# A change to a kernel

A Trainium2 kernel in raw Bass. Each change is traced through the code before it is run; then its result is given, and at the end why.

## The kernel

This version passes the check below. Parts that the changes do not touch are left out, as marked.

~~~python
from contextlib import ExitStack
import concourse.bass as bass
from concourse import mybir
ALU = mybir.AluOpType
ACT = mybir.ActivationFunctionType
AX_X = mybir.AxisListType.X
F32 = mybir.dt.float32
I32 = mybir.dt.int32
U32 = mybir.dt.uint32
P = 128
FMAX = 3.4028234663852886e38
EPS = 1e-5
ROUND = 12582912.0
class Area:
    def __init__(self, mem, lo, hi):
        self.mem, self.at, self.hi = mem, lo, hi
    def take(self, *shape, parts=P, dt=F32):
        n = 1
        for s in shape:
            n *= s
        assert self.at + n <= self.hi, (self.at, n, self.hi)
        ap = self.mem[0:parts, self.at:self.at + n]
        self.at += n + n % 2
        if dt is not F32:
            ap = ap.bitcast(dt)
        if len(shape) > 1:
            names = [f"d{i}" for i in range(len(shape))]
            sizes = {k: v for k, v in zip(names[1:], shape[1:])}
            ap = ap.rearrange(f"p ({' '.join(names)}) -> p {' '.join(names)}", **sizes)
        return ap
class Steps:
    def __init__(self, eng, sem, base=0):
        self.eng, self.sem, self.base, self.n = eng, sem, base, 0
    def mark(self, ins):
        ins.then_inc(self.sem, 1)
        self.n += 1
        return self.n
    def wait(self, n=None):
        self.eng.wait_ge(self.sem, self.base + (self.n if n is None else n))
# ... lines 40 to 46 left out
def after(i, g, b, n=1):
    return i + n, g + (b + n) // 2, (b + n) % 2
def gnn_moe_kernel(nc, x, dst, edge_attr, u, gW1, gb1, gW2, gb2, gate_w, gate_b,
                   ew1, eb1, ew2, eb2, gamma, beta, out):
    N, D = x.shape
    E, EF = edge_attr.shape
    GF = u.shape[1]
    HID = gW1.shape[1]
    NX, _, FF = ew1.shape
    NT = 125
    TILES = N // NT
    MACROS = TILES // 2
    M = 2 * NT
    DC, HC, FC = D // P, HID // P, FF // P
    T = 80
    PIECES = E // T
    CHUNKS = -(-PIECES // P)
    FULL = CHUNKS - 1
    LASTP = PIECES - FULL * P
    PAD = P - LASTP
    SLOTS = CHUNKS * P
    CUTS = [(n * T // 4, (n + 1) * T // 4) for n in range(4)]
    LEVEL = 1
    LEVELS = CHUNKS // LEVEL
    ROWE = 2 * T
    ROWS = E // ROWE
    ST = 5
    GROUPS = TILES // ST
    RING = 2 * ST
    LATE = TILES - 4 * ST
    SLOT_TILES = (2 * N - NX) // P + NX
    EW = DC * FF + FC * D
# ... lines 79 to 102 stand in the diff
    sum_q = s_sum.rearrange("(q t) f -> q t f", t=T)
    max_q = s_max.rearrange("(q t) f -> q t f", t=T)
    with ExitStack() as ctx:
# ... lines 106 to 115 stand in the diff
        ones = k.take(P)
        zeros = k.take(P)
        numbers = k.take(P)
        b1col = k.take(HC)
        cbias = k.take(HC)
        b2bc = k.take(2, D, parts=NT)
        gammabc = k.take(D, parts=NT)
        betabc = k.take(D, parts=NT)
        gwt = k.take(DC, NX)
        gbbc = k.take(NX, parts=NT)
        eb1c = k.take(NX, FC)
        epsc = k.take(1)
# ... lines 128 to 134 stand in the diff
        wsel = k.take(2, TILES, parts=NT)
        IX = k.take(TILES, 2, parts=NT, dt=U32)
        rowU = k.take(TILES, parts=NT, dt=U32)
        mean1, dev_1, rstd_1, nmr_1 = (k.take(2, parts=NT) for _ in range(4))
# ... lines 139 to 141 left out
        code = k.take(2, TILES, parts=NT)
        fromU, intoU = (k.take(SLOT_TILES, dt=U32) for _ in range(2))
        slotf, second = (k.take(SLOT_TILES) for _ in range(2))
# ... lines 145 to 148 left out
        rstd_2, nmr_2 = (k.take(TILES, parts=NT) for _ in range(2))
        mvc = [k.take(CB, 2, parts=NT) for _ in range(2)]
        statc = [k.take(CB, 6, parts=NT) for _ in range(2)]
        sdc = [k.take(CB, parts=NT) for _ in range(2)]
        rsc = [k.take(CB, parts=NT) for _ in range(2)]
        nmc = [k.take(CB, parts=NT) for _ in range(2)]
        a = Area(mem, KEPT, A1)
        Eb = [a.take(T, EF) for _ in range(2)]
        Sb = a.take(T, EF)
        wexp = mem[:, ROUTE_END:ROUTE_END + NX * EW].rearrange("p (e w) -> p e w", e=NX)
        wexp1 = wexp[:, :, 0:DC * FF].rearrange("p e (c f) -> p e c f", c=DC)
        wexp2 = wexp[:, :, DC * FF:EW].rearrange("p e (c d) -> p e c d", c=FC)
        X2T_AT = ROUTE_END
        EARLY = (A1 - ROUTE_END) // EW
        a = Area(mem, A1, TOTAL)
        W_AT = a.at
        W1x = a.take(DC, HID)
# ... lines 166 to 172 stand in the diff
        GC = [a.take(2, 2 * EF, parts=NT) for _ in range(2)]
        IXn = [a.take(2, 2, parts=NT, dt=U32) for _ in range(2)]
        CS = [a.take(2, EF, parts=NT) for _ in range(2)]
        diff, take_c, take_p = (a.take(2, EF, parts=NT) for _ in range(3))
        RAW = [a.take(2, 2, EF, parts=NT) for _ in range(2)]
        NB = [a.take(2, 3, EF, parts=NT) for _ in range(2)]
# ... lines 179 to 187 stand in the diff
        Dst = a.take(CHUNKS, T, dt=I32)
        L = a.take(CHUNKS * P, parts=64)
        CT = [a.take(3, P, parts=64) for _ in range(2)]
        CR = [a.take(2, EF) for _ in range(2)]
        a = Area(mem, WORK + 8 * D, WORK_END)
        headf = a.take(CHUNKS)
        diag = a.take(SLOTS)
        HS = a.take(SLOTS, parts=64)
        junk = [a.take(ROWS, parts=NT) for _ in range(2)]
        rowjunk = [a.take(ROWE, parts=NT) for _ in range(2)]
        SR = a.take(RING, ROWE, parts=NT, dt=I32)
# ... lines 199 to 203 left out
        a = Area(mem, KEPT, X2T_AT)
# ... lines 205 to 213 left out
        a = Area(mem, one_hot, X2T_AT)
        tcmp = a.take(SLOT_TILES, NX, parts=1)
        tsum = a.take(SLOT_TILES, parts=1)
        a = Area(mem, KEPT, ROUTE_END)
        XG = [a.take(D) for _ in range(2)]
        XgT = [a.take(DC, P) for _ in range(2)]
        w1now = [a.take(DC, FF) for _ in range(2)]
# ... lines 221 to 229 stand in the diff
            return ps[0:parts, n * 512 + lo:n * 512 + hi]
        keep = [bank(7, b * 2 * T, (b * 2 + 1) * T) for b in range(2)]
        bound = [bank(7, (b * 2 + 1) * T, (b * 2 + 2) * T) for b in range(2)]
# ... lines 233 to 238 left out
        starts_ready, ends_got, index_ready = sem("starts_ready"), sem("ends_got"), sem("index_ready")
# ... lines 240 to 253 left out
        xr_got = [sem(f"xr_got{i}") for i in range(2)]
        residual_ready, x1_ready = sem("residual_ready"), sem("x1_ready")
# ... lines 256 to 258 left out
        x1_st, x2_st = sem("x1_rows_stored"), sem("x2_rows_stored")
# ... lines 260 to 265 left out
        xt_psum, xt_ready, h1_psum, w1_staged = sem("xt_psum"), sem("xt_ready"), sem("h1_psum"), sem("w1_staged")
        h2_ready, y_psum, y_ready = sem("h2_ready"), sem("y_psum"), sem("y_ready")
        yo_stored = [sem(f"expert_rows_stored{i}") for i in range(2)]
        fx_got = [sem(f"final_x1_got{i}") for i in range(DEEP)]
        fy_got = [sem(f"final_y_got{i}") for i in range(DEEP)]
        f_x2, f_step, f_read, f_var, f_sd, f_stat, f_norm, f_scaled, f_beta, f_out = (sem(f"final_{n}") for n in ("x2", "step", "y_read", "var", "sd", "stat", "norm", "scaled", "beta", "out"))
        out_stored = [sem(f"out_stored{i}") for i in range(2)]
        dve_free = sem("dve_done_with_route")
        passed = sem("waits_passed")
        def hold(eng, sem, value):
            eng.wait_ge(sem, value)
            eng.sem_inc(passed, 1)
        def row(ap, parts):
            return ap.rearrange("(o n) -> o n", o=1).to_broadcast([parts, ap.shape[0]])
        def spread(ap, axis, n):
            shape = list(ap.shape)
            shape.insert(axis, n)
            return ap.unsqueeze(axis).to_broadcast(shape)
        block = ctx.enter_context(nc.Block())
        @block.sync
        def _(sp):
            sp.dma_start(Dst[:, 1:CHUNKS, :], dst_rows[LASTP:PIECES, :].rearrange("(s p) t -> p s t", p=P)).then_inc(ld_dst, 16)
            sp.dma_start(Dst[PAD:P, 0, :], dst_rows[0:LASTP, :]).then_inc(ld_dst, 16)
            sp.dma_start(Dst[0:PAD, 0, :], dst_rows[0:PAD, :]).then_inc(ld_dst, 16)
            def load_edges(b, lo, first=0):
                for t0, t1 in CUTS:
                    sp.dma_start(Eb[b][first:P, t0:t1, :], edges_q[bass.ds(lo, P - first), t0:t1, :]).then_inc(e_got[b], 16)
            load_edges(0, PIECES - P)
            load_edges(1, PIECES - 2 * P)
            def weight(dst_ap, src):
                sp.dma_start(dst_ap, src).then_inc(ld_w, 16)
            weight(W1x, gW1[0:D, :].rearrange("(c p) h -> p c h", p=P))
            weight(W1a, gW1[D:D + 3 * EF, :].rearrange("(s f) h -> f s h", f=EF))
            weight(W2, gW2.rearrange("(c p) d -> p c d", p=P))
            weight(b2bc, spread(row(gb2, NT), 1, 2))
            weight(betabc, row(beta, NT))
# ... lines 302 to 304 left out
            def edge_chunk(s, g, b):
                sp.wait_ge(sum_scanned, s + 1)
                for t0, t1 in CUTS:
                    sp.dma_start(sum_q[bass.ds(s * P, P), t0:t1, :], Sb[:, t0:t1, :]).then_inc(st_sum, 16)
                sp.wait_ge(max_scanned, s + 1)
                for t0, t1 in CUTS:
                    sp.dma_start(max_q[bass.ds(s * P, P), t0:t1, :], Eb[b][:, t0:t1, :]).then_inc(st_max[b], 16)
                sp.wait_ge(carry_ready, s + 1)
                sp.dma_start(carry[bass.ds(s * P, P)], CR[b].rearrange("p s f -> p (s f)")).then_inc(st_car[b], 16)
# ... lines 314 to 321 stand in the diff
                sp.sem_inc(chunk_done, 1)
                if isinstance(s, int) and s + 2 == FULL:
                    load_edges(b, 0, PAD)
                elif not isinstance(s, int) or s + 2 < FULL:
                    load_edges(b, PIECES - 3 * P - s * P)
            edge_chunk(0, 0, 0)
            edge_chunk(1, 0, 1)
            in_pairs(sp, CHUNKS, edge_chunk, ahead=4, first=2)
            def expert_weights(e):
                sp.dma_start(wexp1[:, bass.ds(e, 1)], ew1[bass.ds(e, 1)].rearrange("e (c p) f -> p e c f", p=P)).then_inc(w_loaded, 16)
                sp.dma_start(wexp2[:, bass.ds(e, 1)], ew2[bass.ds(e, 1)].rearrange("e (c p) d -> p e c d", p=P)).then_inc(w_loaded, 16)
            for e in range(EARLY):
                expert_weights(e)
            sp.wait_ge(logits, MACROS + 1)
            sp.wait_ge(x2_st, (MACROS + 1) * 16)
            sp.wait_ge(x1_st, (MACROS + 1) * 16)
            with sp.Fori(EARLY, NX) as e:
                expert_weights(e)
            sp.wait_ge(dve_free, 1)
            sp.dma_start(eb2bc, eb2.rearrange("(o e) d -> o e d", o=1).to_broadcast([P, NX, D])).then_inc(eb2_loaded, 16)
            def load_x1(n):
                m0, m1 = BATCHES[n]
                sp.dma_start(FX1[n % DEEP][:, 0:2 * (m1 - m0)].rearrange("p (i a) d -> p i a d", a=2), batch_rows(x1_d, m0, m1)).then_inc(fx_got[n % DEEP], 16)
            def load_y(n):
# ... lines 346 to 352 stand in the diff
            sp.wait_ge(yo_stored[1], SLOT_TILES // 2 * 16)
            for n in range(DEEP):
                load_y(n)
            for n, (m0, m1) in enumerate(BATCHES):
                if n + DEEP < len(BATCHES):
                    sp.wait_ge(f_read, n + 1)
                    load_y(n + DEEP)
                    sp.wait_ge(f_x2, n + 1)
# ... lines 361 to 369 stand in the diff
            st.mark(pool.memset(ident, 0.0))
            st.mark(pool.memset(upper, 1.0))
            st.mark(pool.memset(ones, 1.0))
            st.mark(pool.memset(zeros, 0.0))
            st.mark(pool.memset(epsc, EPS))
            st.mark(pool.memset(rpow, -0.5))
            st.mark(pool.iota(slot_no, pattern=[[P, SLOT_TILES]], base=0, channel_multiplier=1,
                              allow_small_or_imprecise_dtypes=True))
# ... lines 378 to 386 stand in the diff
                               pattern=[[-1, P]], channel_multiplier=1)
            pool.affine_select(out=upper, in_=upper, compare_op=ALU.is_gt, fill=0.0, base=0,
                               pattern=[[1, NT]], channel_multiplier=-1).then_inc(consts, 1)
            pool.tensor_scalar(below, node, 0.5, None, ALU.subtract).then_inc(below_ready, 1)
            for n in range(GROUPS):
                lo, hi = TILES - (n + 1) * ST, TILES - n * ST
                pool.wait_ge(rows_ready, n + 1)
                for j in range(lo, hi):
                    slot = n * ST + j - lo
                    if slot >= RING:
                        pool.wait_ge(row_counted, slot - RING + 1)
                    pool.indirect_dma_start(out=SR[:, slot % RING, :], out_offset=None, in_=dst2,
                                            in_offset=bass.IndirectOffsetOnAxis(rowU[:, j:j + 1], 0)).then_inc(row_got[slot % RING], 16)
            pool.wait_ge(index_ready, 1)
            def gather(i, g, b):
                level = pool.value_load(gatei[0:1, bass.ds(MACROS - 1 - i, 1)], min_val=1, max_val=LEVELS)
                hold(pool, turned, i + 1)
                pool.tensor_copy(IXn[b], IX[:, bass.ds(2 * (MACROS - 1 - i), 2), :]).then_inc(ix_copied, 1)
                pool.wait_ge(ix_copied, i + 1)
                hold(pool, chunk_done, level * LEVEL)
                for lv in range(1, LEVELS + 1):
                    edges, pieces = lv * LEVEL * P * T, lv * LEVEL * P
# ... lines 409 to 425 left out
            def norm1(i):
                s2 = Steps(pool, norm1_step, i * 2)
                hold(pool, moments1_step, i * 4 + 4)
                s2.mark(pool.tensor_scalar(dev_1, dev_1, 1.0 / D, EPS, ALU.mult, ALU.add))
                s2.wait()
                s2.mark(pool.tensor_tensor(rstd_1, dev_1, rpow, ALU.pow))
                s2.wait()
                pool.tensor_tensor(nmr_1, mean1, rstd_1, ALU.mult).then_inc(rstd1_ready, 1)
            def add_rows(i):
                pool.wait_ge(g_out, i + 2)
                pool.wait_ge(residual_ready, 2 * i + 2)
                pool.tensor_tensor(GO, GO, RES, ALU.add).then_inc(x1_ready, 1)
            def norm2(i):
                s2 = Steps(pool, norm2_step, i * 2)
                hold(pool, moments2_step, i * 4 + 4)
                s2.mark(pool.tensor_scalar(dev_2, dev_2, 1.0 / D, EPS, ALU.mult, ALU.add))
                hold(pool, norm2_step, i * 2 + 1)
                at = bass.ds(2 * (MACROS - 1 - i), 2)
                s2.mark(pool.tensor_tensor(rstd_2[:, at], dev_2, rpow, ALU.pow))
                hold(pool, norm2_step, i * 2 + 2)
                pool.tensor_tensor(nmr_2[:, at], mean2, rstd_2[:, at], ALU.mult).then_inc(rstd2_ready, 1)
            def residual(i, g, b):
                if not isinstance(i, int) or i:
# ... lines 449 to 455 stand in the diff
                more = not isinstance(i, int) or i + 1 < MACROS
                norm = not isinstance(i, int) or i >= 1
                if norm:
# ... lines 459 to 480 left out
            pool.wait_ge(x2_st, (MACROS + 1) * 16)
            pool.wait_ge(slots_ready, 1)
            pool.wait_ge(dve_free, 1)
            def next_from(i, g, b):
                if not isinstance(i, int) or i >= 2:
                    hold(pool, xg_got[b], g * 16)
                pool.tensor_copy(slot_now[b], fromU[:, bass.ds(i, 1)]).then_inc(slot_copied, 1)
            def next_into(i, g, b):
                if not isinstance(i, int) or i >= 2:
                    hold(pool, yo_stored[b], g * 16)
                pool.tensor_copy(into_now[b], intoU[:, bass.ds(i, 1)]).then_inc(into_copied, 1)
            def slot_rows(i, g, b):
                hold(pool, xt_psum, i + 1)
                hold(pool, slot_copied, i + 1)
                pool.indirect_dma_start(out=XG[b], out_offset=None, in_=x2_d,
                                        in_offset=bass.IndirectOffsetOnAxis(slot_now[b], 0)).then_inc(xg_got[b], 16)
            def expert_rows(i, g, b):
                hold(pool, y_ready, i + 3)
                hold(pool, into_copied, i + 1)
                pool.indirect_dma_start(out=ya_d, out_offset=bass.IndirectOffsetOnAxis(into_now[b], 0), in_=YO[b], in_offset=None).then_inc(yo_stored[b], 16)
# ... lines 501 to 514 left out
            slots_step(1, 0, 1)
            in_pairs(pool, SLOT_TILES, slots_step, ahead=5, first=2)
            def add_beta(n):
                a = 2 * (BATCHES[n][1] - BATCHES[n][0])
# ... lines 519 to 525 stand in the diff
                pool.tensor_tensor(FN[n % 2][:, 0:a], FN[n % 2][:, 0:a], spread(gammabc, 1, a), ALU.mult).then_inc(f_scaled, 1)
            pool.wait_ge(yo_stored[0], (SLOT_TILES - SLOT_TILES // 2) * 16)
            pool.wait_ge(yo_stored[1], SLOT_TILES // 2 * 16)
            add_beta(0)
            add_beta(1)
            for n in range(len(BATCHES)):
                times_gamma(n)
                if n + 2 < len(BATCHES):
                    add_beta(n + 2)
        @block.scalar
        def _(act):
            def param(dst_ap, src, slow=False):
                act.dma_start(dst_ap, src, allow_slow_non_contiguous=slow).then_inc(ld_par, 16)
            param(b1row, gb1.rearrange("(c p) -> c p", p=P))
            param(urow, u[0:1, :])
# ... lines 541 to 547 stand in the diff
                for j in range(TILES - (n + 1) * ST, TILES - n * ST):
                    at = n * ST + j - (TILES - (n + 1) * ST)
                    if at >= 2:
                        act.wait_ge(heads_counted, at - 1)
                    act.activation(junk[at % 2], ps[0:NT, PAD:SLOTS:2], ACT.Sign, bias=below[:, j:j + 1], scale=-1.0,
                                   accum_out=heads_seen[:, j:j + 1]).then_inc(heads_counted, 1)
            def count_row(n):
                for j in range(TILES - (n + 1) * ST, TILES - n * ST):
                    at = n * ST + j - (TILES - (n + 1) * ST)
# ... lines 557 to 559 left out
                    act.activation(rowjunk[at % 2], SR[:, at % RING, :], ACT.Sign, bias=below[:, j:j + 1], scale=-1.0,
                                   accum_out=rows_seen[:, j:j + 1]).then_inc(row_counted, 1)
            def pick_rows(n):
                lo, hi = TILES - (n + 1) * ST, TILES - n * ST
                act.wait_ge(heads_counted, (n + 1) * ST)
                act.activation(rowf[:, lo:hi], heads_seen[:, lo:hi], ACT.Relu, bias=rowbias, scale=0.5).then_inc(row_step, 1)
                act.wait_ge(row_step, n + 1)
                act.activation(rowU[:, lo:hi], rowf[:, lo:hi], ACT.Identity).then_inc(rows_ready, 1)
# ... lines 568 to 573 left out
            act.activation(HS, ps[0:64, 0:SLOTS], ACT.Identity).then_inc(heads_copied, 1)
            act.wait_ge(u_psum, 1)
            act.activation(u0, bank(4, HC, HC + 1, GF), ACT.Identity).then_inc(u_ready, 1)
# ... lines 577 to 580 left out
            act.activation(cbias, bank(4, 0, HC), ACT.Identity).then_inc(cbias_ready, 1)
            act.wait_ge(eb1_psum, 1)
            act.activation(eb1c.rearrange("p e c -> p (e c)"), bank(3, 0, NX * FC), ACT.Identity).then_inc(eb1_ready, 1)
# ... lines 584 to 589 left out
            def carry_in(i, g, b):
                act.wait_ge(gathered[b], (g + 1) * 6 * 16)
                for a in range(2):
                    act.activation(CS[b][:, a, :], GC[b][:, a, 0:EF], ACT.Identity, scale=cp[:, bass.ds(2 * (MACROS - 1 - i) + a, 1)])
                hold(act, diffed, i + 1)
                for a in range(2):
                    act.activation(take_p[:, a, :], diff[:, a, :], ACT.Sign, scale=cp[:, bass.ds(2 * (MACROS - 1 - i) + a, 1)]).then_inc(pick_step, 1)
# ... lines 597 to 599 left out
                act.activation(take_p, take_c, ACT.Identity, bias=ones[0:NT, 0:1], scale=-1.0).then_inc(carried, 1)
            def moments1(i, g, b, part):
                s2 = Steps(act, moments1_step, i * 4)
                if part == 0:
                    act.wait_ge(xr_got[b], (g + 1) * 16)
# ... lines 605 to 619 stand in the diff
                    j = bass.ds(2 * (MACROS - 1 - i) + a, 1)
                    act.activation(NB[b][:, a, 0:2, :], RAW[b][:, a, :, :], ACT.Identity, scale=has[:, j])
# ... lines 622 to 628 stand in the diff
                act.activation(XT[b], bank(0, 0, DC * M).rearrange("p (c n) -> p c n", c=DC), ACT.Identity)
                act.activation(AT[b][:, 0:2, :], bank(1, 0, 2 * M, EF).rearrange("p (s n) -> p s n", s=2), ACT.Identity)
                act.activation(AT[b][:, 2, :], bank(2, 0, M, EF), ACT.Identity).then_inc(turned_out, 1)
            def relu(i, g, hc):
# ... lines 633 to 635 left out
                act.activation(H[:, hc, :], bank(3 + hc % 2, 0, M), ACT.Relu, bias=cbias[:, hc:hc + 1]).then_inc(h_ready, 1)
            def moments2(i, part):
                s2 = Steps(act, moments2_step, i * 4)
                if part == 0:
# ... lines 640 to 642 left out
                    for a in range(2):
                        s2.mark(act.activation(dropped2, GO[:, a, :], ACT.Identity, scale=-1.0 / D, accum_out=mean2[:, a:a + 1]))
                        s2.wait()
                else:
                    s2.n = 2
                    for a in range(2):
                        s2.mark(act.activation(dropped2, GO[:, a, :], ACT.Square, bias=mean2[:, a:a + 1], accum_out=dev_2[:, a:a + 1]))
                        s2.wait()
            def write_x2(i):
                act.wait_ge(rstd2_ready, i + 1)
                act.wait_ge(x2_turned, i + 1)
                hold(act, x2_st, (i + 1) * 16)
                for a in range(2):
                    ins = act.activation(X2now[:, a, :], GO[:, a, :], ACT.Identity, bias=nmr_2[:, bass.ds(2 * (MACROS - 1 - i) + a, 1)],
                                         scale=rstd_2[:, bass.ds(2 * (MACROS - 1 - i) + a, 1)])
# ... lines 658 to 667 stand in the diff
                act.activation(x2T, bank(6, 0, DC * M).rearrange("p (c n) -> p c n", c=DC), ACT.Identity).then_inc(x2_out, 1)
            def take_logits(r):
                act.wait_ge(logits, r + 2)
                act.activation(Lo[:, bass.ds(2 * (MACROS - 1 - r), 2), :], bank(6, 0, 2 * NX, NT).rearrange("p (a e) -> p a e", a=2),
                               ACT.Identity).then_inc(logits_out, 1)
            def take_g(i, g, b):
                act.wait_ge(g_psum, i + 2)
                act.wait_ge(x1_st, (i + 1) * 16)
                for a in range(2):
                    ins = act.activation(GO[:, a, :], bank(5, a * D, (a + 1) * D, NT), ACT.Identity)
                ins.then_inc(g_out, 1)
            def gnn_step(i, g, b):
# ... lines 680 to 682 left out
                for hc in range(HC):
# ... lines 684 to 696 left out
                    if hc == 4 and (not isinstance(i, int) or i + 2 < MACROS):
                        act.wait_ge(residual_ready, 2 * i + 2)
# ... lines 699 to 726 left out
            def expert_relu(i, g, b):
                e = act.value_load(texp[0:1, bass.ds(i, 1)], min_val=0, max_val=NX - 1)
                act.wait_ge(h1_psum, i + 1)
                act.wait_ge(y_psum, i + 1)
                for c in range(FC):
                    ins = act.activation(hT[b][:, c, :], bank(2 + b, c * P, (c + 1) * P), ACT.Relu,
                                         bias=eb1c[:, bass.ds(e, 1), c])
                ins.then_inc(h2_ready, 1)
            in_pairs(act, SLOT_TILES, expert_relu)
            def normed_again(n):
                m0, m1 = BATCHES[n]
                act.wait_ge(fx_got[n % DEEP], (n // DEEP + 1) * 16)
                if n >= 2:
# ... lines 740 to 746 stand in the diff
                act.wait_ge(f_var, n + 1)
                act.activation(sdc[n % 2][:, 0:tiles], mvc[n % 2][:, 0:tiles, 1], ACT.Sqrt, bias=epsc[0:NT]).then_inc(f_sd, 1)
            def last_norm(n):
                m0, m1 = BATCHES[n]
# ... lines 751 to 753 left out
                for a in range(2 * (m1 - m0)):
                    ins = act.activation(FN[n % 2][:, a, :], FS[n % 2][:, a, :], ACT.Identity, bias=nmc[n % 2][:, a:a + 1], scale=rsc[n % 2][:, a:a + 1])
# ... lines 756 to 759 left out
            for n in range(len(BATCHES)):
                if n + 1 < len(BATCHES):
# ... lines 762 to 765 left out
        def _(pe):
# ... lines 767 to 850 left out
            for kk in range(2):
                def place(n, g, b, kk=kk):
                    pe.wait_ge(oh_ready, n + 1 + kk * (TILES // OB))
# ... lines 854 to 857 left out
            pe.matmul(slots, zeros[0:NT, 0:P], ones[0:NT, 0:SLOT_TILES], start=False, stop=True).then_inc(slots_psum, 1)
# ... lines 859 to 878 left out
            def expert2(i, g, b):
# ... lines 880 to 882 left out
                for c in range(FC):
                    ins = pe.matmul(bank(6 + b, 0, D), hT[b][:, c, :], w(c * D, D), start=(c == 0), stop=(c == FC - 1))
# ... lines 885 to 896 left out
        def _(dve):
            dve.sem_inc(st_sum, 16 * len(CUTS))
            st = Steps(dve, dve_setup)
            def op(ins, then=None):
                st.mark(ins)
                st.wait()
            dve.wait_ge(ld_dst, 3 * 16)
            op(dve.tensor_copy(headf, Dst[:, :, 0]))
            dve.wait_ge(consts, 1)
            dve.tensor_tensor(diag.rearrange("p (c n) -> p c n", n=P), spread(ident, 1, CHUNKS), spread(headf, 2, P), ALU.mult).then_inc(diag_ready, 1)
            def link_heads():
                op(dve.memset(L[:, 0:1], 0.0))
# ... lines 909 to 912 left out
            for b in range(2):
                st.mark(dve.memset(keep[b], 0.0))
            st.wait()
            op(dve.memset(CT[1][0:32], 0.0))
            op(dve.memset(CT[1][32:64], -FMAX))
            def edges(s, g, b):
                now = bass.ds(CHUNKS - 1 - s, 1)
# ... lines 920 to 923 left out
                m1 = Steps(dve, mask_step, s * 3)
                m1.mark(dve.tensor_tensor(keep[b][:, 0:T - 1], Dst[:, now, 0:T - 1].rearrange("p o t -> p (o t)"),
                                          Dst[:, now, 1:T].rearrange("p o t -> p (o t)"), ALU.is_equal))
                m1.wait()
                m1.mark(dve.tensor_scalar(bound[b], keep[b], 2.0, -1.0, ALU.mult, ALU.add))
                m1.wait()
                m1.mark(dve.tensor_scalar(bound[b], bound[b], FMAX, None, ALU.mult))
                m1.wait()
# ... lines 932 to 944 left out
                for n, rows in enumerate((Sb, Eb[b])):
                    for q in range(4):
                        s1.mark(dve.transpose(CT[b][32 * n:32 * n + 32, :, 32 * q:32 * q + 32],
                                              rows[32 * q:32 * q + 32, 0, :].rearrange("p (b c) -> p b c", b=3)))
                s1.wait()
                for n, (mask, o0, o1) in enumerate(((L[0:32], ALU.mult, ALU.add), (L[32:64], ALU.min, ALU.max))):
                    for r in range(3):
                        s1.mark(dve.tensor_tensor_scan(out=CT[b][32 * n:32 * n + 32, r, ::-1], data0=mask[:, bass.ds(s * P, P)], data1=CT[b][32 * n:32 * n + 32, r, ::-1],
                                                       initial=CT[1 - b][32 * n:32 * n + 32, r, 0:1], op0=o0, op1=o1))
                s1.wait()
                for n in range(2):
                    for q in range(4):
                        s1.mark(dve.transpose(CR[b][32 * q:32 * q + 32, n, :].rearrange("p (b c) -> p b c", b=3),
                                              CT[b][32 * n:32 * n + 32, :, 32 * q:32 * q + 32]))
                s1.wait()
                assert s1.n == 22
# ... lines 961 to 966 left out
            def index(lo, hi, part):
                c = slice(lo, hi)
                m = slice(lo // 2, hi // 2)
# ... lines 970 to 975 stand in the diff
                op(dve.scalar_tensor_tensor(out=tA[:, c], in0=tC[:, c], scalar=-2.0 * P * T, in1=tA[:, c], op0=ALU.mult, op1=ALU.add))
                op(dve.tensor_scalar(IX[:, c, 0], tA[:, c], float(T * (PAD + FULL * P)), None, ALU.add))
                op(dve.tensor_scalar(gatei[:, m], tC[0:1, lo:hi:2], -1.0, float(CHUNKS), ALU.mult, ALU.add))
                op(dve.tensor_scalar(tB[:, c], tB[:, c], 1.0, None, ALU.add))
                op(dve.tensor_scalar(cp[:, c], tB[:, c], float(T), None, ALU.mult))
                op(dve.tensor_scalar(tB[:, c], tB[:, c], float(PIECES - 1), None, ALU.min))
                floors(tC[:, c], tB[:, c], P, PAD)
# ... lines 983 to 988 stand in the diff
                op(dve.tensor_scalar(tA[:, c], tA[:, c], 1.0, None, ALU.max))
                op(dve.reciprocal(tB[:, c], tA[:, c]))
# ... lines 991 to 997 stand in the diff
            index(0, LATE, 2)
            in_pairs(dve, CHUNKS, edges, first=2)
            def each_tile(v):
                return spread(v, 1, TILES)
            def each_expert(v):
                return spread(v, 2, NX)
            dve.wait_ge(chunk_done, CHUNKS)
            for e in range(NX):
                st.mark(dve.memset(ioe[:, :, e:e + 1], float(NX - e)))
            st.mark(dve.memset(keepm, 1.0))
            st.wait()
# ... lines 1009 to 1042 left out
            op(dve.tensor_tensor(incl, incl, spread(eE, 2, TILES), ALU.add))
            for kk, O in enumerate((Oa, Ob)):
                op(dve.tensor_tensor(Rk, O, incl.rearrange("p e j -> p j e"), ALU.mult))
                op(dve.tensor_reduce(loq[:, kk, :], Rk, AX_X, ALU.add))
# ... lines 1047 to 1050 left out
            op(dve.scalar_tensor_tensor(out=loq.rearrange(flat2), in0=hiq.rearrange(flat2), scalar=-float(P), in1=loq.rearrange(flat2), op0=ALU.mult, op1=ALU.add))
            for kk in range(2):
                def hi_rows(n, g, b, kk=kk):
                    dve.wait_ge(hot_used, n + 1 + kk * (TILES // OB))
                    dve.tensor_tensor(OL[b], spread(numbers[0:NT], 1, OB), spread(loq[:, kk, bass.ds(n * OB, OB)], 2, P), ALU.is_equal)
                    for m in range(OB):
                        j = bass.ds(n * OB + m, 1)
                        ins = dve.scalar_tensor_tensor(out=OH[b][:, m, :], in0=numbers[0:NT, 0:SLOT_TILES], scalar=hiq[:, kk, j],
                                                       in1=code[:, kk, j].to_broadcast([NT, SLOT_TILES]), op0=ALU.is_equal, op1=ALU.mult)
                    ins.then_inc(oh_ready, 1)
                in_pairs(dve, TILES // OB, hi_rows)
            dve.wait_ge(slots_psum, 1)
# ... lines 1063 to 1069 stand in the diff
            op(dve.tensor_scalar(tB, v0[:, 1, :], 1.0, None, ALU.add))
            op(dve.reciprocal(wsel[:, 0, :], tB))
            op(dve.tensor_tensor(wsel[:, 1, :], wsel[:, 0, :], v0[:, 1, :], ALU.mult))
            dve.sem_inc(dve_free, 1)
# ... lines 1074 to 1076 left out
            def stage_w1(i, g, b):
                e = dve.value_load(texp[0:1, bass.ds(i, 1)], min_val=0, max_val=NX - 1)
                if not isinstance(i, int) or i >= 2:
                    dve.wait_ge(h1_psum, i - 1)
                dve.tensor_copy(w1now[b].rearrange("p c f -> p (c f)"), wexp[:, bass.ds(e, 1), 0:DC * FF].rearrange("p o w -> p (o w)")).then_inc(w1_staged, 1)
            def take_y(i, g, b):
                e = dve.value_load(texp[0:1, bass.ds(i, 1)], min_val=0, max_val=NX - 1)
# ... lines 1084 to 1086 left out
                dve.tensor_tensor(YO[b], bank(6 + b, 0, D), eb2bc[:, bass.ds(e, 1), :].rearrange("p o d -> p (o d)"), ALU.add).then_inc(y_ready, 1)
# ... lines 1088 to 1101 left out
            def add_expert(n, kk):
                m0, m1 = BATCHES[n]
                b = n % 2
                if kk == 0:
                    dve.wait_ge(f_x2, n + 1)
                    dve.wait_ge(fy_got[n % DEEP], (n // DEEP + 1) * 32)
                elif n >= 2:
# ... lines 1109 to 1115 stand in the diff
                    dve.sem_inc(f_read, 1)
            def moments(n):
                b, tiles = n % 2, 2 * (BATCHES[n][1] - BATCHES[n][0])
                for a in range(tiles):
                    f1.mark(dve.bn_stats(statc[b][:, a, :], FS[b][:, a, :]))
                f1.wait()
                for a in range(tiles):
                    f1.mark(dve.bn_aggr(mvc[b][:, a, :], statc[b][:, a, :]))
                f1.wait()
                dve.sem_inc(f_var, 1)
            def scale_shift(n):
                b, tiles = n % 2, 2 * (BATCHES[n][1] - BATCHES[n][0])
                dve.wait_ge(f_sd, n + 1)
                f1.mark(dve.reciprocal(rsc[b][:, 0:tiles], sdc[b][:, 0:tiles]))
                f1.wait()
                dve.scalar_tensor_tensor(out=nmc[b][:, 0:tiles], in0=mvc[b][:, 0:tiles, 0], scalar=-1.0, in1=rsc[b][:, 0:tiles],
                                         op0=ALU.mult, op1=ALU.mult).then_inc(f_stat, 1)
            def finish(n):
                tiles = 2 * (BATCHES[n][1] - BATCHES[n][0])
# ... lines 1135 to 1141 stand in the diff
            add_expert(0, 1)
            moments(0)
            for n in range(len(BATCHES)):
                if n + 1 < len(BATCHES):
                    add_expert(n + 1, 0)
                scale_shift(n)
                if n + 1 < len(BATCHES):
# ... lines 1149 to 1172 left out
~~~

## The check

Each version is built for the chip and then run in the instruction-level simulator with its race detector on. The run must end, and the outputs must be finite and agree with the reference within bounds. A version can fail by a data race, a semaphore race, a deadlock, NaN or inf, wrong values, a read of memory that it has not written, or a refusal by the build. The simulator fills memory that was never written with NaN and refuses most reads of bytes that still belong to an earlier tile.

## Change 1, to the kernel above

~~~diff
--- before.py
+++ after.py
@@ -79,24 +79,26 @@
     OB = 5
     EJ = NX * TILES
     KEYS = 8192
+    PADDED = MACROS * 2 * P
+    SPREAD = P - 16
     BATCHES = [(0, 1)] + [(m, m + 2) for m in range(1, MACROS - 2, 2)] + [(MACROS - 2, MACROS - 1), (MACROS - 1, MACROS)]
     CB = 4
     DEEP = 4
     HID_U = D + 3 * EF
     LINKS = [(lo, min(lo + 512, SLOTS)) for lo in range(0, SLOTS, 512)]
-    assert TILES * NT == N and PIECES * T == E and ROWS * ROWE == E and TILES % ST == 0 and PAD % 2 == 0 and N <= KEYS
+    assert TILES * NT == N and PIECES * T == E and ROWS * ROWE == E and TILES % ST == 0 and PAD % 2 == 0 and PADDED <= KEYS
     s_sum = nc.dram_tensor("run_sum", [SLOTS * T, EF], F32).ap()
     s_max = nc.dram_tensor("run_max", [SLOTS * T, EF], F32).ap()
     carry = nc.dram_tensor("piece_carry", [SLOTS, 2 * EF], F32).ap()
-    x2_d = nc.dram_tensor("x2_normed", [N, D], F32).ap()
-    x1_d = nc.dram_tensor("x1_rows", [N, D], F32).ap()
+    x2_d = nc.dram_tensor("x2_normed", [PADDED, D], F32).ap()
+    x1_d = nc.dram_tensor("x1_rows", [PADDED, D], F32).ap()
     ya_d = nc.dram_tensor("expert_rows", [2 * KEYS + SLOT_TILES * P, D], F32).ap()
-    def by_macro(t):
-        return t.rearrange("(i a p) d -> i p a d", a=2, p=NT)
     def by_pair(t):
-        return t.rearrange("(i p a) d -> i p a d", a=2, p=NT)
+        return t.rearrange("(i p a) d -> i p a d", a=2, p=P)
     def batch_rows(t, m0, m1):
-        return t[m0 * M:m1 * M].rearrange("(i p a) d -> p i a d", a=2, p=NT)
+        return by_pair(t)[m0:m1].rearrange("i p a d -> p i a d")
+    def node_rows_of(m):
+        return x[bass.ds(m * M, 2 * P)].rearrange("(p a) d -> p a d", a=2)
     dst2 = dst.rearrange("(r c) -> r c", c=ROWE)
     dst_rows = dst.rearrange("(q t) -> q t", t=T)
     edges_q = edge_attr.rearrange("(q t) f -> q t f", t=T)
@@ -106,10 +108,10 @@
         def sem(name):
             return ctx.enter_context(nc.semaphore(name))
         TOTAL = 53200
-        KEPT = 5700
+        KEPT = 5760
         mem = ctx.enter_context(nc.sbuf_tensor("mem", [P, TOTAL], F32))
         A1 = KEPT + 3 * T * EF
-        ROUTE_END = 18700
+        ROUTE_END = 18760
         k = Area(mem, 0, KEPT)
         ident = k.take(P)
         upper = k.take(NT, parts=NT)
@@ -128,7 +130,8 @@
         node = k.take(TILES, parts=NT)
         below = k.take(TILES, parts=NT)
         heads_seen, rows_seen, rowf, endn, has, cp, rch, tA, tB, tC = (k.take(TILES, parts=NT) for _ in range(10))
-        startn = k.take(TILES + 1, parts=NT)
+        startn = k.take(TILES + 2, parts=NT)
+        nextn = k.take(TILES, parts=NT)
         rowbias = k.take(1, parts=NT)
         rpow = k.take(2, parts=NT)
         slot_no = k.take(SLOT_TILES)
@@ -166,7 +169,7 @@
         W1a = a.take(3, HID, parts=EF)
         W2 = a.take(HC, D)
         WORK = a.at
-        XR = [a.take(2, D, parts=NT) for _ in range(2)]
+        XR = [a.take(2, D) for _ in range(2)]
         XN = [a.take(2, D, parts=NT) for _ in range(2)]
         GM = [a.take(2, EF, parts=NT) for _ in range(2)]
         GS = [a.take(2, EF, parts=NT) for _ in range(2)]
@@ -179,9 +182,11 @@
         XT = [a.take(DC, M) for _ in range(2)]
         AT = [a.take(3, M, parts=EF) for _ in range(2)]
         H = a.take(HC, M)
-        GO = a.take(2, D, parts=NT)
+        GOp = a.take(2, D)
+        GO = GOp[0:NT]
         RES = a.take(2, D, parts=NT)
-        X2now = a.take(2, D, parts=NT)
+        X2p = a.take(2, D)
+        X2now = X2p[0:NT]
         x2T = a.take(DC, M)
         dropped2 = a.take(D, parts=NT)
         WORK_END = a.at
@@ -221,9 +226,9 @@
         hT = [a.take(FC, P) for _ in range(2)]
         YO = [a.take(D) for _ in range(2)]
         eb2bc = a.take(NX, D)
-        FX1 = [a.take(CB, D, parts=NT) for _ in range(DEEP)]
+        FX1 = [a.take(CB, D) for _ in range(DEEP)]
         a = Area(mem, ROUTE_END, TOTAL)
-        FY = [[a.take(CB, D, parts=NT) for _ in range(2)] for _ in range(DEEP)]
+        FY = [[a.take(CB, D) for _ in range(2)] for _ in range(DEEP)]
         FX2, FT, FS, FN, FB, FO = ([a.take(CB, D, parts=NT) for _ in range(2)] for _ in range(6))
         ps = ctx.enter_context(nc.psum_tensor("ps", [P, 8 * 512], F32))
         def bank(n, lo=0, hi=512, parts=P):
@@ -314,8 +319,8 @@
                 if isinstance(s, int) and s < 2:
                     lo, hi = ((LATE, TILES), (0, LATE))[s]
                     sp.wait_ge(starts_ready, s + 1)
-                    sp.dma_start(endn[0:NT - 1, lo:hi], startn[1:NT, lo:hi]).then_inc(ends_got, 16)
-                    sp.dma_start(endn[NT - 1:NT, lo:hi], startn[0:1, lo + 1:hi + 1]).then_inc(ends_got, 16)
+                    sp.dma_start(nextn[0:NT - 1, lo:hi], startn[1:NT, lo:hi]).then_inc(ends_got, 16)
+                    sp.dma_start(nextn[NT - 1:NT, lo:hi], startn[0:1, lo + 2:hi + 2]).then_inc(ends_got, 16)
                 sp.wait_ge(st_sum, (s + 2) * 16 * len(CUTS))
                 sp.wait_ge(st_max[b], (g + 1) * 16 * len(CUTS))
                 sp.wait_ge(st_car[b], (g + 1) * 16)
@@ -346,7 +351,7 @@
                 m0, m1 = BATCHES[n]
                 for kk in range(2):
                     sp.dma_start(FY[n % DEEP][kk][:, 0:2 * (m1 - m0)].rearrange("p (i a) d -> p i a d", a=2),
-                                 batch_rows(ya_d[kk * KEYS:kk * KEYS + N], m0, m1)).then_inc(fy_got[n % DEEP], 16)
+                                 batch_rows(ya_d[kk * KEYS:kk * KEYS + PADDED], m0, m1)).then_inc(fy_got[n % DEEP], 16)
             for n in range(DEEP):
                 load_x1(n)
             sp.wait_ge(yo_stored[0], (SLOT_TILES - SLOT_TILES // 2) * 16)
@@ -361,9 +366,12 @@
                     sp.wait_ge(f_beta, n + 1)
                     load_x1(n + DEEP)
                 sp.wait_ge(f_out, n + 1)
-                sp.dma_start(out[m0 * M:m1 * M].rearrange("(a p) d -> p a d", p=NT), FO[n % 2][:, 0:2 * (m1 - m0)]).then_inc(out_stored[n % 2], 16)
+                rows = out[m0 * M:m1 * M].rearrange("(i p a) d -> p i a d", a=2, p=NT)
+                done = FO[n % 2][:, 0:2 * (m1 - m0)].rearrange("p (i a) d -> p i a d", a=2)
+                sp.dma_start(rows[0:SPREAD], done[0:SPREAD]).then_inc(out_stored[n % 2], 16)
+                sp.dma_start(rows[SPREAD:NT], done[SPREAD:NT]).then_inc(out_stored[n % 2], 16)
             for b in range(2):
-                sp.wait_ge(out_stored[b], (len(BATCHES) + 1 - b) // 2 * 16)
+                sp.wait_ge(out_stored[b], (len(BATCHES) + 1 - b) // 2 * 32)
         @block.gpsimd
         def _(pool):
             st = Steps(pool, consts_step)
@@ -378,9 +386,9 @@
             st.mark(pool.memset(rowbias, 0.5 * ROWS - 1.0))
             st.mark(pool.iota(numbers, pattern=[[1, P]], base=0, channel_multiplier=0,
                               allow_small_or_imprecise_dtypes=True))
-            st.mark(pool.iota(node, pattern=[[NT, TILES]], base=0, channel_multiplier=1,
+            st.mark(pool.iota(node, pattern=[[M, MACROS], [1, 2]], base=0, channel_multiplier=2,
                               allow_small_or_imprecise_dtypes=True))
-            st.mark(pool.iota(code, pattern=[[KEYS, 2], [M, MACROS], [1, 2]], base=-2 * KEYS, channel_multiplier=2,
+            st.mark(pool.iota(code, pattern=[[KEYS, 2], [2 * P, MACROS], [1, 2]], base=-2 * KEYS, channel_multiplier=2,
                               allow_small_or_imprecise_dtypes=True))
             st.wait()
             pool.affine_select(out=ident, in_=ident, compare_op=ALU.not_equal, fill=1.0, base=0,
@@ -449,7 +457,7 @@
                     pool.wait_ge(x1_ready, i)
                 pool.wait_ge(xr_got[b], (g + 1) * 16)
                 pool.wait_ge(node_rows, i + 1)
-                pool.tensor_tensor(RES, XN[b], XR[b], ALU.add).then_inc(residual_ready, 1)
+                pool.tensor_tensor(RES, XN[b], XR[b][0:NT], ALU.add).then_inc(residual_ready, 1)
                 pool.wait_ge(residual_ready, 2 * i + 1)
                 pool.tensor_tensor(RES, RES, b2bc, ALU.add).then_inc(residual_ready, 1)
             def rows_step(i, g, b):
@@ -519,7 +527,7 @@
                 pool.wait_ge(fx_got[n % DEEP], (n // DEEP + 1) * 16)
                 if n >= 2:
                     pool.wait_ge(f_out, n - 1)
-                pool.tensor_tensor(FB[n % 2][:, 0:a], FX1[n % DEEP][:, 0:a], spread(betabc, 1, a), ALU.add).then_inc(f_beta, 1)
+                pool.tensor_tensor(FB[n % 2][:, 0:a], FX1[n % DEEP][0:NT, 0:a], spread(betabc, 1, a), ALU.add).then_inc(f_beta, 1)
             def times_gamma(n):
                 a = 2 * (BATCHES[n][1] - BATCHES[n][0])
                 pool.wait_ge(f_norm, n + 1)
@@ -541,7 +549,8 @@
             param(W1u, gW1[HID_U:HID_U + GF, :])
             param(eb1row, eb1.rearrange("e (c p) -> (e c) p", p=P))
             for b in range(2):
-                act.dma_start(XR[b], by_macro(x)[MACROS - 1 - b:MACROS - b]).then_inc(xr_got[b], 16)
+                rows = NT if b == 0 else P
+                act.dma_start(XR[b][0:rows], x[N - M * (b + 1):N - M * (b + 1) + 2 * rows].rearrange("(p a) d -> p a d", a=2)).then_inc(xr_got[b], 16)
             for sm in (x1_st, x2_st):
                 act.sem_inc(sm, 16)
             def count_heads(n):
@@ -605,15 +614,15 @@
                     if not isinstance(i, int) or i:
                         act.wait_ge(rstd1_ready, i)
                     for a in range(2):
-                        s2.mark(act.activation(dropped2, XR[b][:, a, :], ACT.Identity, scale=-1.0 / D, accum_out=mean1[:, a:a + 1]))
+                        s2.mark(act.activation(dropped2, XR[b][0:NT, a, :], ACT.Identity, scale=-1.0 / D, accum_out=mean1[:, a:a + 1]))
                         s2.wait()
                 else:
                     s2.n = 2
                     for a in range(2):
-                        s2.mark(act.activation(dropped2, XR[b][:, a, :], ACT.Square, bias=mean1[:, a:a + 1], accum_out=dev_1[:, a:a + 1]))
+                        s2.mark(act.activation(dropped2, XR[b][0:NT, a, :], ACT.Square, bias=mean1[:, a:a + 1], accum_out=dev_1[:, a:a + 1]))
                         s2.wait()
             def load_x(i, b):
-                act.dma_start(XR[b], by_macro(x)[bass.ds(MACROS - 1 - i, 1)]).then_inc(xr_got[b], 16)
+                act.dma_start(XR[b], node_rows_of(MACROS - 1 - i)).then_inc(xr_got[b], 16)
             def mask_rows(i, g, b):
                 act.wait_ge(joined, i + 2)
                 for a in range(2):
@@ -622,7 +631,7 @@
                     act.activation(NB[b][:, a, 2, :], RAW[b][:, a, 0, :], ACT.Identity, scale=rch[:, j])
                 act.wait_ge(rstd1_ready, i + 1)
                 for a in range(2):
-                    ins = act.activation(XN[b][:, a, :], XR[b][:, a, :], ACT.Identity, bias=nmr_1[:, a:a + 1], scale=rstd_1[:, a:a + 1])
+                    ins = act.activation(XN[b][:, a, :], XR[b][0:NT, a, :], ACT.Identity, bias=nmr_1[:, a:a + 1], scale=rstd_1[:, a:a + 1])
                 ins.then_inc(node_rows, 1)
             def take_turned(i, g, b):
                 act.wait_ge(turned, i + 3)
@@ -658,10 +667,10 @@
                 ins.then_inc(x2_rows, 1)
             def store_x1(i):
                 act.wait_ge(x1_ready, i + 1)
-                act.dma_start(by_pair(x1_d)[bass.ds(MACROS - 1 - i, 1)], GO).then_inc(x1_st, 16)
+                act.dma_start(by_pair(x1_d)[bass.ds(MACROS - 1 - i, 1)], GOp).then_inc(x1_st, 16)
             def store_x2(i):
                 act.wait_ge(x2_rows, i + 1)
-                act.dma_start(by_pair(x2_d)[bass.ds(MACROS - 1 - i, 1)], X2now).then_inc(x2_st, 16)
+                act.dma_start(by_pair(x2_d)[bass.ds(MACROS - 1 - i, 1)], X2p).then_inc(x2_st, 16)
             def take_x2(r):
                 act.wait_ge(x2_turned, r + 2)
                 act.wait_ge(logits, r + 1)
@@ -740,7 +749,7 @@
                     act.wait_ge(f_read, n - 1)
                 for a in range(2 * (m1 - m0)):
                     j = 2 * m0 + a
-                    ins = act.activation(FX2[n % 2][:, a, :], FX1[n % DEEP][:, a, :], ACT.Identity, bias=nmr_2[:, j:j + 1], scale=rstd_2[:, j:j + 1])
+                    ins = act.activation(FX2[n % 2][:, a, :], FX1[n % DEEP][0:NT, a, :], ACT.Identity, bias=nmr_2[:, j:j + 1], scale=rstd_2[:, j:j + 1])
                 ins.then_inc(f_x2, 1)
             def deviation(n):
                 tiles = 2 * (BATCHES[n][1] - BATCHES[n][0])
@@ -970,6 +979,7 @@
                 op(dve.tensor_scalar(startn[:, c], rowf[:, c], float(ROWE), 0.5 * ROWE, ALU.mult, ALU.add))
                 op(dve.scalar_tensor_tensor(out=startn[:, c], in0=rows_seen[:, c], scalar=0.5, in1=startn[:, c], op0=ALU.mult, op1=ALU.add))
                 dve.sem_inc(starts_ready, 1)
+                op(dve.tensor_copy(endn[:, lo:hi:2], startn[:, lo + 1:hi:2]))
                 op(dve.tensor_scalar(tA[:, c], startn[:, c], float(E - 1), None, ALU.min))
                 floors(tB[:, c], tA[:, c], T, 0)
                 floors(tC[:, c], tB[:, c], P, PAD)
@@ -983,6 +993,7 @@
                 op(dve.scalar_tensor_tensor(out=tB[:, c], in0=tC[:, c], scalar=-2.0 * P, in1=tB[:, c], op0=ALU.mult, op1=ALU.add))
                 op(dve.tensor_scalar(IX[:, c, 1], tB[:, c], float(PAD + FULL * P), None, ALU.add))
                 dve.wait_ge(ends_got, part * 32)
+                op(dve.tensor_copy(endn[:, lo + 1:hi:2], nextn[:, lo:hi:2]))
                 op(dve.tensor_tensor(cp[:, c], cp[:, c], endn[:, c], ALU.is_lt))
                 op(dve.tensor_tensor(tA[:, c], endn[:, c], startn[:, c], ALU.subtract))
                 op(dve.tensor_scalar(has[:, c], tA[:, c], 1.0, None, ALU.min))
@@ -991,7 +1002,7 @@
                 op(dve.tensor_tensor(rch[:, c], tB[:, c], has[:, c], ALU.mult))
                 dve.sem_inc(index_ready, 1)
             dve.wait_ge(row_counted, TILES - LATE)
-            op(dve.memset(startn[:, TILES:TILES + 1], float(E)))
+            op(dve.memset(startn[:, TILES:TILES + 2], float(E)))
             index(LATE, TILES, 1)
             edges(1, 0, 1)
             dve.wait_ge(row_counted, TILES)
@@ -1063,7 +1074,7 @@
             op(dve.tensor_scalar(slotf, bank(0, 0, SLOT_TILES), float(2 * KEYS), None, ALU.add))
             op(dve.tensor_scalar(second, slotf, float(KEYS), None, ALU.is_ge))
             op(dve.scalar_tensor_tensor(out=second, in0=second, scalar=-float(KEYS), in1=slotf, op0=ALU.mult, op1=ALU.add))
-            op(dve.tensor_scalar(fromU, second, float(N - 1), None, ALU.min))
+            op(dve.tensor_scalar(fromU, second, float(PADDED - 2 * P + M - 1), None, ALU.min))
             op(dve.scalar_tensor_tensor(out=second, in0=slotf, scalar=float(2 * KEYS), in1=slot_no, op0=ALU.is_ge, op1=ALU.mult))
             dve.tensor_tensor(intoU, slotf, second, ALU.add).then_inc(slots_ready, 1)
             dve.wait_ge(e_gap, 1)
@@ -1109,7 +1120,7 @@
                     dve.wait_ge(f_norm, n - 1)
                 before, after_ = ((FX2[b], FT[b]), (FT[b], FS[b]))[kk]
                 for a in range(2 * (m1 - m0)):
-                    f1.mark(dve.scalar_tensor_tensor(out=after_[:, a, :], in0=FY[n % DEEP][kk][:, a, :], scalar=wsel[:, kk, 2 * m0 + a:2 * m0 + a + 1],
+                    f1.mark(dve.scalar_tensor_tensor(out=after_[:, a, :], in0=FY[n % DEEP][kk][0:NT, a, :], scalar=wsel[:, kk, 2 * m0 + a:2 * m0 + a + 1],
                                                      in1=before[:, a, :], op0=ALU.mult, op1=ALU.add))
                 f1.wait()
                 if kk == 1:
@@ -1135,7 +1146,7 @@
                 dve.wait_ge(f_scaled, n + 1)
                 dve.wait_ge(f_beta, n + 1)
                 if n >= 2:
-                    dve.wait_ge(out_stored[n % 2], n // 2 * 16)
+                    dve.wait_ge(out_stored[n % 2], n // 2 * 32)
                 dve.tensor_tensor(FO[n % 2][:, 0:tiles], FN[n % 2][:, 0:tiles], FB[n % 2][:, 0:tiles], ALU.add).then_inc(f_out, 1)
             f1 = Steps(dve, f_step)
             add_expert(0, 0)
~~~

### Trace

1. Hunks, in order.
- Constants: `PADDED`, `SPREAD = 112`; `x1_d`, `x2_d` grow to `PADDED` rows; `by_pair` uses `p=P`; `node_rows_of` reads 256 rows of `x`.
- `KEPT` 5760, `ROUTE_END` 18760.
- `startn` gains a column; new `nextn`.
- `XR` has 128 partitions.
- `GOp`, `X2p` have 128 partitions; `GO`, `X2now` become their `[0:NT]` views.
- `FX1`, `FY` have 128 partitions.
- The shift DMAs write `nextn`, with offset `lo + 2`.
- `load_y` slices `PADDED` rows of `ya_d`.
- The output store becomes two DMAs; the final `out_stored` wait counts 32.
- `node` and `code` iotas change pattern.
- `XR[b][0:NT]` in `residual`.
- `FX1[...][0:NT]` in `add_beta`.
- First `XR` loads: 125 partitions for b=0, 128 for b=1.
- `moments1` slices; `load_x` uses `node_rows_of`.
- `mask_rows` slices.
- `store_x1`, `store_x2` store `GOp`, `X2p`.
- `normed_again` slices.
- Two new copies into `endn` in `index`.
- `startn` memset covers two columns.
- `fromU` clamp changes.
- `add_expert` slices `FY`.
- `finish` waits `n // 2 * 32`.

2. Is the node numbering consistent? With NT=125 and M=250, `node[p, 2m+a] = 250m + a + 2p`. `node_rows_of(m)` puts row `250m + 2p + a` at partition p, slot a. The output view `"(i p a) d -> p i a d"` with `p=NT` gives row `m0*250 + 250i + 2p + a`. All three agree. `code[p, kk, 2m+a] = -2*KEYS + kk*KEYS + 256m + a + 2p`, which is the row that `by_pair` with `p=P` gives in the padded tensors.

3. Do the `x` loads stay in bounds? For b=0 the slice is `x[N-250 : N]`, 125 partitions. For b=1 it is `x[N-500 : N-244]`, 128 partitions. `load_x(i)` reads rows `250m` to `250m+255` with `m = MACROS-1-i`. The prologue covers i=0 and 1, so m is at most `MACROS-3` if later calls begin at i=2; the call site is partly left out. Even m=`MACROS-2` ends at N-245. Every compute read of `XR` is cut to `[0:NT]`, so partitions 125 to 127 of `XR[0]` are not read in the printed lines.

4. Is `endn` right? For an even column j the node after `250m+2p` is column j+1 of the same partition: `endn[:, lo:hi:2] = startn[:, lo+1:hi:2]`. For an odd column the next node is the even column at partition p+1: `nextn[0:124, lo:hi] = startn[1:125, lo:hi]`, then `endn[:, lo+1:hi:2] = nextn[:, lo:hi:2]`. At p=124 the next node is partition 0 of the next macro: `startn[0:1, lo+2:hi+2]`. For part 1, hi=TILES, this reaches columns TILES and TILES+1, both set to E by the widened memset, which `op` completes before `index(LATE, TILES, 1)` raises `starts_ready`. For part 2 it reaches LATE and LATE+1, written in part 1. `LATE = TILES - 20` and TILES is even (`TILES = 2*MACROS` for the iota to fill `node`), so lo is even. The copy from `nextn` follows `dve.wait_ge(ends_got, part * 32)`, two DMAs of 16 per part. Part 2's DMAs wait on `starts_ready` ≥ 2, raised after part 1 ended, so counts do not mix. The first new copy reads `startn` while the DMA also only reads it. Both copies are SBUF fp32 on VectorE and are fenced by `op`.

5. Space. The kept area gains 1 + TILES words plus rounding; `KEPT` gains 60. N is not printed. `PADDED <= 8192` bounds MACROS at 32 and TILES at 64, so `nextn` may need up to 64 words against 60 plus unknown slack. The total cannot be formed, as lines 139 to 148 are left out. `A1` moves up 60 words; the partition count in `take` costs no extra columns.

6. The `out_stored` counts. Each batch adds 32 to `out_stored[n % 2]`. `finish(2)` waits for 32 on semaphore 0: both DMAs of batch 0. Batch 2's stores wait on `f_out` ≥ 3, raised by `finish(2)` itself, so no later increment fills the count. `finish(n)` in the middle waits `n // 2 * 32`, and the last wait is batches per parity times 32. The two DMAs cover partitions 0–111 and 112–124, disjoint. These waits hold.

7. Who writes partitions 125 to 127 of `GOp` under that name? `take_g` writes `GO[:, a, :]`, and `add_rows` writes `pool.tensor_tensor(GO, GO, RES, ALU.add)`; `GO = GOp[0:NT]` spans partitions 0–124. For `X2p`, `write_x2` writes `X2now[:, a, :]`, again 0–124. The diff adds no memset. `store_x1(0)` then issues `act.dma_start(by_pair(x1_d)[...], GOp)` over all 128 partitions.

8. Did another name write those bytes? `GOp` lies in the area from `WORK`, after `XR`, `XN` (together 8·D words), the gather buffers, `XT`, `AT` and `H`. The second overlay starts at `WORK + 8 * D` and holds `headf`, `diag` (128 partitions, SLOTS words), `HS` (64 partitions), `junk`, `rowjunk` and `SR` (125 partitions). Only `headf` and `diag` write partitions 125–127 there, and they come first in the overlay. `XT[b]` alone takes `DC*250` words twice and `H` takes `HC*250` before `GOp` begins. `Dst`, `L`, `CT`, `CR` are taken after `WORK_END` and the weights before `WORK`. D and SLOTS are not printed, so whether `diag` stretches as far as `GOp` cannot be computed; `X2p` sits a further 4·D words on. The printed lines show no write of these three partitions before the first store. The DMA at i=0, after `x1_ready` ≥ 1, therefore reads unwritten SBUF on every schedule, and `store_x2(0)` does the same.

9. Where does that data go if the copy is tolerated? It lands in rows `256m+250` to `256m+255` of `x1_d` and `x2_d`, and returns into partitions 125–127 of `FX1`, which `add_beta` and `normed_again` slice away. For `x2_d`, real slots gather rows `256m+2p+a` with p<125. An empty slot has `slotf = 2*KEYS`, `second = KEYS`, clamped to `PADDED - 256 + 249`, which is p=124, a=1 of the last macro, a written row. So the NaN fill would not reach arithmetic through `XG`.

10. `ya_d`. Scatters go to `intoU`: `kk*KEYS + 256m + 2p + a` for p<125, or `2*KEYS + slot_no` for empty slots. Rows `256m+250` to `256m+255` of each half are never scattered to. `load_y` now reads all 128 partitions through `batch_rows`, so it reads DRAM that nothing wrote; `add_expert` slices `[0:NT]` afterwards. This is a second unwritten read, later than step 8's.

11. Weighing. Indices, bounds and semaphore counts close in steps 2 to 6, apart from the kept-area sum that cannot be formed. Two reads of never-written memory are present on every schedule: the full-height stores of `GOp` and `X2p`, first, and the padded rows of `ya_d`, second. The fill does not flow into an output, so wrong values or an output NaN are not expected; the Trainium skill does not say how a DMA of unwritten bytes is treated, but the check lists such a read as a failure. The forecast is a failure at the first `store_x1`, reading partitions 125–127 of `GOp`.

Verdict before the run: it reads memory that it has not written, or goes out of bounds (chance of passing: 17 in 100).

### Result

The version read memory that it had not written, or went out of bounds.

~~~text
RuntimeError: Attempt to read data for sbuf tensor mem (id: 6) accessed memory that's partially uninitialized
~~~

## Trying a fix

Steps 7 and 8 found it: `mem` in the message is the tensor that holds `GOp` and `X2p`, whose partitions 125 to 127 go unwritten into `store_x1` and `store_x2`. The message gives no address. Step 10's padded rows of `ya_d` are the same slip, so they are mended too.

~~~diff
--- before.py
+++ after.py
@@ -277,4 +277,5 @@
         out_stored = [sem(f"out_stored{i}") for i in range(2)]
         dve_free = sem("dve_done_with_route")
+        ya_pads = sem("expert_pad_rows")
         passed = sem("waits_passed")
         def hold(eng, sem, value):
@@ -341,4 +342,7 @@
             sp.wait_ge(x2_st, (MACROS + 1) * 16)
             sp.wait_ge(x1_st, (MACROS + 1) * 16)
+            for kk in range(2):
+                sp.dma_start(by_pair(ya_d[kk * KEYS:kk * KEYS + PADDED])[:, NT:P],
+                             x[0:2 * (P - NT) * MACROS].rearrange("(i p a) d -> i p a d", a=2, p=P - NT)).then_inc(ya_pads, 16)
             with sp.Fori(EARLY, NX) as e:
                 expert_weights(e)
@@ -353,4 +357,5 @@
                     sp.dma_start(FY[n % DEEP][kk][:, 0:2 * (m1 - m0)].rearrange("p (i a) d -> p i a d", a=2),
                                  batch_rows(ya_d[kk * KEYS:kk * KEYS + PADDED], m0, m1)).then_inc(fy_got[n % DEEP], 16)
+            sp.wait_ge(ya_pads, 32)
             for n in range(DEEP):
                 load_x1(n)
@@ -489,4 +494,5 @@
             pool.wait_ge(x2_st, (MACROS + 1) * 16)
             pool.wait_ge(slots_ready, 1)
+            pool.wait_ge(ya_pads, 32)
             pool.wait_ge(dve_free, 1)
             def next_from(i, g, b):
@@ -552,6 +558,6 @@
                 rows = NT if b == 0 else P
                 act.dma_start(XR[b][0:rows], x[N - M * (b + 1):N - M * (b + 1) + 2 * rows].rearrange("(p a) d -> p a d", a=2)).then_inc(xr_got[b], 16)
-            for sm in (x1_st, x2_st):
-                act.sem_inc(sm, 16)
+            for sm, tile in ((x1_st, GOp), (x2_st, X2p)):
+                act.dma_start(tile[NT:P], x[0:2 * (P - NT)].rearrange("(p a) d -> p a d", a=2)).then_inc(sm, 16)
             def count_heads(n):
                 for j in range(TILES - (n + 1) * ST, TILES - n * ST):
~~~

The pad partitions get finite rows of `x`. Each fill replaces the old seed of 16, so `take_g(0)` and `write_x2(0)` wait for it and every later count stands. With 96 features `GOp` starts beyond `diag`, so no printed tile overwrites the pads early. The pad rows of `ya_d` are written before the scatters and loads, under one new semaphore. The left-out lines 199 to 203 and any hidden fault elsewhere remain the risk. Chance of passing: 80 in 100.

The patched version passed the check.

The run confirms that with both kinds of padding written the check passes, in the simulator and not on a chip. The patch cures the fault: finite rows reach the bytes before the stores. Of its hunks only the fill of `GOp` and `X2p` writes unwritten bytes of `mem`, the tensor that the message names; that the `ya_d` hunk was needed is not proven. The wait before `load_x1` is more order than needed: `load_x1` reads `x1_d`, and `load_y` already follows the pads through `yo_stored`.

## Why change 1 failed

The rule comes from the check: a DMA store's read of SBUF memory never written is refused, whether or not the values are used. Before the change the stores read `GO` and `X2now` when these were 125-partition tiles, so each store read just what the engines had written. By the printed code only the checker objects: pad rows return into partitions that `[0:NT]` slices drop, and `fromU` never selects them.

The trace in hindsight. Steps 7 and 8 decided it. Step 5 is false three times. "lines 139 to 148 are left out": lines 142 to 144 are printed. "gains 1 + TILES words": `startn` already took `TILES + 1` rounded up to `TILES + 2`, so the gain is exactly TILES. "may need up to 64 words": TILES is even and a multiple of `ST = 5`, so at most 60, within the 60 added to `KEPT`; the doubt closed on paper.

Step 8's "cannot be computed" is false: `ps[0:64, 0:SLOTS]` bounds SLOTS at 4,096 and CHUNKS at 32, so `diag` ends at most 4,128 words past `WORK + 8 * D`, while with EF = 96 (three blocks of 32) `GM` to `NB` and `AT` alone take 5,924 words before `GOp`. Its "on every schedule" rested on left-out lines after `SR`; the message shows that some bytes stayed unwritten.

The first result settles step 11's doubt for SBUF sources, not for DRAM: the patched version fills the pad rows of `ya_d` too, so no run tested that read alone.

To carry over. When a tile is widened, as here from 125 to 128 partitions, so that a DMA can move it whole, find the instruction that writes the added partitions before the first store, and do the same for the pad rows of any DRAM tensor read back at full height.
